# A change to a kernel

A Trainium2 kernel in raw Bass. Each change is traced through the code before it is run; then its result is given, and at the end why.

## The inputs

The reference program's inputs, by name, type and shape:

~~~text
x: float32 [16, 64, 256]
ctx_2048: float32 [16, 64, 256]
mask_BxS2_bk0: bool [16, 64]
g_xattn: float32 [2]
g_ffn: float32 [2]
L0_xattn_w: float32 [256]
L0_xattn_u: float32 [256]
L0_ffn_w_gate_up: float32 [2048, 256]
L0_ffn_w_proj: float32 [256, 1024]
L1_ffn_weight: float32 [256, 256]
L1_ffn_weight_scale: float32 []
L1_ffn_bias: float32 [256]
~~~

## The kernel

This version passes the check below. Parts that the changes do not touch are left out, as marked.

~~~python
from contextlib import ExitStack
import concourse.bass as bass
from concourse import mybir
from concourse.alu_op_type import AluOpType as ALU
ACT = mybir.ActivationFunctionType
AX_X = mybir.AxisListType.X
F32 = mybir.dt.float32
BF16 = mybir.dt.bfloat16
FP16 = mybir.dt.float16
U16 = mybir.dt.uint16
U8 = mybir.dt.uint8
P = 128
LN_EPS = 1e-5
RMS_EPS = 2.0 ** -23
GROUP = 64
HALF_UP = 0.5 + 2.0 ** -9
# ... lines 17 to 23 left out
def gated_blocks(nc, x, ctx_in, mask, g_xattn, g_ffn, w_decay, u_bonus, w_gate_up, w_proj,
                 w_lin, w_lin_scale, b_lin, out):
    B, T, C = x.shape
    H = w_proj.shape[1]
    NTOK = B * T
    TILES = NTOK // P
    CHUNKS = 2
    TPC = TILES // CHUNKS
    CT = TPC * P
    BPC = B // CHUNKS
    CH = C // P
    HT = H // P
    RG = 4
    PAIRS = 6
    GU_PAIRS = 4
    assert (C, T, H, CT) == (256, 64, 1024, 512)
    with ExitStack() as ctx:
        def sb(name, shape, dt=F32):
            return ctx.enter_context(nc.sbuf_tensor(name, shape, dt))
        def sem(name):
            return ctx.enter_context(nc.semaphore(name))
        ps = ctx.enter_context(nc.psum_tensor("ps", [P, 8, 512], F32))
# ... lines 46 to 49 left out
        wgu_raw = sb("wgu_raw", [P, RG, 4, C])
        wp_raw = sb("wp_raw", [P, 2, H])
        wlin_raw = sb("wlin_raw", [P, 2, C])
        wT = sb("wT", [P, PAIRS, 1024], BF16)
        wabs = sb("wabs", [P, PAIRS, 1024], BF16)
        wscale = sb("wscale", [P, PAIRS, 1024], BF16)
        wmask = sb("wmask", [P, 2, 1024], BF16)
        wsign = sb("wsign", [P, 2, 1024], BF16)
        ident = sb("ident", [P, P])
        group_ones = sb("group_ones", [P, P], BF16)
        group_pick = sb("group_pick", [P, 2], BF16)
# ... lines 61 to 68 left out
        wcol = sb("wcol", [P, CH])
        ucol = sb("ucol", [P, CH])
# ... lines 71 to 74 left out
        gates = sb("gates", [P, 4])
        tg = sb("tg", [P, 4])
        dec = sb("dec", [P, CH, CT])
        GR = sb("GR", [P, 2, CHUNKS * CH, BPC, T])
        Gs, R = GR[:, 0, :, :, :], GR[:, 1, :, :, :]
        GV = sb("GV", [P, CHUNKS * CH, BPC, T])
        SV = sb("SV", [P, CHUNKS * CH, CT])
        S1 = sb("S1", [P, CHUNKS * CH, CT])
# ... lines 83 to 89 left out
        gmax = sb("gmax", [P, 2])
        gmax_all = sb("gmax_all", [P, 2])
        prod = sb("prod", [P, 1])
        pexp = sb("pexp", [P, 1])
        pscale = sb("pscale", [P, 1])
        rms_eps = sb("rms_eps", [P, 1])
# ... lines 96 to 115 left out
        wls = sb("wls", [P, 1])
        wl = sb("wl", [P, CH, C])
        wl_parts = sb("wl_parts", [P, 3, CH, C], BF16)
# ... lines 119 to 123 left out
        hhi = wgu_raw.rearrange("p g r c -> p (g r c)").bitcast(FP16).rearrange("p (h j t) -> p h j t", h=CHUNKS, j=HT)
        hlo = GR.rearrange("p g k b t -> p (g k b t)").bitcast(FP16).rearrange("p (h j t) -> p h j t", h=CHUNKS, j=HT)
        qT = S1.rearrange("p (h c) t -> p h c t", h=CHUNKS)
        ET = wp_raw[:, 0, :].rearrange("p (h t) -> p h t", h=CHUNKS)
        wl_res = wp_raw[:, 1, :].rearrange("p (a c o) -> p a c o", a=2, c=CH)
        xqb, xqe = (wmask[:, n, :].rearrange("p (k t) -> p k t", k=2) for n in range(2))
        xqm = wsign[:, 0, :].rearrange("p (k t) -> p k t", k=2)
        xqt = GV[:, 0:2, :, :].rearrange("p k b t -> p k (b t)")
        num = GV
        y = SV
        xn3T = den.rearrange("p (a b) t -> p a (b t)", a=CH)
        xq = wabs[:, 0:2, :]
        res = xs
        in_x = [sem("in_x0"), sem("in_x1")]
        in_ctx = [sem("in_ctx0"), sem("in_ctx1")]
        in_wgu = [sem(f"in_wgu{i}") for i in range(RG)]
# ... lines 140 to 145 stand in the diff
        ident_ready = sem("ident_ready")
        const_ready = sem("const_ready")
# ... lines 148 to 158 left out
        ctxT_ready = sem("ctxT_ready")
        G_ready = sem("G_ready")
# ... lines 161 to 168 left out
        res_ready = [sem(f"res_ready{i}") for i in range(4)]
# ... lines 170 to 176 left out
        wT_ready = sem("wT_ready")
        wabs_ready = sem("wabs_ready")
# ... lines 179 to 184 stand in the diff
        gmax_done = sem("gmax_done")
        pscale_ready = sem("pscale_ready")
        xnT_ps = sem("xnT_ps")
        xhi_ready = sem("xhi_ready")
        xlo_ready = sem("xlo_ready")
# ... lines 190 to 195 left out
        hlo_ready = sem("hlo_ready")
        sqsum_ready = sem("sqsum_ready")
        msq_ps = sem("msq_ps")
        msq_ready = sem("msq_ready")
        rinv_ready = sem("rinv_ready")
        proj_ps = sem("proj_ps")
# ... lines 202 to 214 left out
        wlT_ps = sem("wlT_ps")
        wl_f = sem("wl_f")
        wl_ready = sem("wl_ready")
        resb_ready = sem("resb_ready")
        xq_ready = sem("xq_ready")
# ... lines 220 to 226 stand in the diff
        wgu_t = w_gate_up.rearrange("(g r p) c -> g p r c", g=RG, p=P)
        wp_t = w_proj.rearrange("(d p) h -> p d h", p=P)
# ... lines 229 to 242 stand in the diff
            for s in range(2):
                sp.dma_start(mask_u8[64 * s:64 * s + 64, :, :], mask_t[s].partition_broadcast(64)).then_inc(in_mask, 16)
            for k in range(4):
                sp.wait_ge(fin_ready, k + 1)
                sp.dma_start(out_t[:, 2 * k:2 * k + 2, :], res[:, 2 * k:2 * k + 2, :]).then_inc(out_done, 16)
            sp.wait_ge(out_done, 64)
        @block.gpsimd
        def _(pool):
            own = [0]
            def link(ins):
                own[0] += 1
                ins.then_inc(own_p, 1)
                pool.wait_ge(own_p, own[0])
# ... lines 256 to 263 left out
            pool.memset(Gs[:, :, :, 0:1], 0.0)
            pool.memset(GV[:, :, :, 0:1], 0.0)
            pool.memset(R[:, :, :, 0:1], 1.0).then_inc(edges_ready, 1)
            pool.memset(dec[:, :, :], 1.0).then_inc(dec_0, 1)
            pool.wait_ge(dec_0, 1)
            pool.memset(dec.rearrange("p c (b t) -> p c b t", t=T)[:, :, :, 0:1], 0.0).then_inc(dec_0, 1)
            pool.wait_ge(dec_0, 2)
            pool.wait_ge(decay_exp, 1)
# ... lines 272 to 277 stand in the diff
                link(pool.tensor_scalar(ve[:, k, :], mv[:, k, :, 1], LN_EPS, 1.0, ALU.add, ALU.mult))
                pool.tensor_tensor(rstd[:, k, :], ve[:, k, :], minus_half[:, :], ALU.pow).then_inc(rstd_ready[stage], 1)
            def wkv_out(k):
                pool.wait_ge(Rv_ready, k + 1)
                pool.tensor_tensor(num[:, k, :, :], num[:, k, :, :], SV[:, k, :].rearrange("p (b t) -> p b t", t=T),
                                   ALU.add).then_inc(num_ready, 1)
                pool.wait_ge(num_ready, k + 1)
                pool.wait_ge(inv_ready, k + 1)
                pool.tensor_tensor(y[:, k, :], num[:, k, :, :].rearrange("p b t -> p (b t)"), den[:, k, :],
                                   ALU.mult).then_inc(y_ready, 1)
# ... lines 288 to 300 stand in the diff
            pool.wait_ge(in_bias, 16)
            pool.wait_ge(tg_ready, 1)
            link(pool.tensor_scalar(bias_g[:, :], bias_bc[:, :], tg[:, 3:4], 0.0, ALU.mult, ALU.add))
            def sum_squares(h):
                for j in range(HT):
                    pool.wait_ge(sq_ready, h * HT + j + 1)
                    if j == 0:
                        pool.tensor_scalar(sqsum[:, h, :], sq[:, 0, :], 1.0, 0.0, ALU.mult, ALU.add).then_inc(sqsum_ready, 1)
# ... lines 309 to 315 stand in the diff
                    if h == 1 and j == 2:
                        power(2, 0)
            def rms_power(h):
                pool.wait_ge(msq_ready, h + 1)
                pool.tensor_tensor(rinv[:, h, :], msq[:, h, :], minus_half[:, :], ALU.pow).then_inc(rinv_ready, 1)
            def add_bias(h):
                pool.wait_ge(xn_ready[3], h + 1)
                for i in range(TPC):
                    n = h * TPC + i
                    ins = pool.tensor_tensor(res[:, n, :], res[:, n, :], bias_g[:, :], ALU.add)
                ins.then_inc(resb_ready, 1)
            pool.wait_ge(wl_f, 1)
            pool.tensor_scalar(wl_parts[:, 0, :, :], wl[:, :, :], 1.0, 0.0, ALU.mult, ALU.add).then_inc(wl_ready, 1)
            pool.wait_ge(wl_ready, 1)
            pool.tensor_tensor(wl_res[:, 0, :, :], wl[:, :, :], wl_parts[:, 0, :, :], ALU.subtract).then_inc(wl_ready, 1)
            pool.wait_ge(wl_ready, 2)
            pool.tensor_scalar(wl_parts[:, 1, :, :], wl_res[:, 0, :, :], 1.0, 0.0, ALU.mult, ALU.add).then_inc(wl_ready, 1)
            pool.wait_ge(wl_ready, 3)
            pool.tensor_tensor(wl_parts[:, 2, :, :], wl_res[:, 0, :, :], wl_parts[:, 1, :, :], ALU.subtract).then_inc(wl_ready, 1)
            sum_squares(0)
            sum_squares(1)
            power(3, 0)
            add_bias(0)
            rms_power(1)
            power(2, 1)
            power(3, 1)
            pool.wait_ge(amax_ready, 1)
            pool.partition_all_reduce(amax_all[:, :], amax1[:, :], P, bass.bass_isa.ReduceOp.max).then_inc(amax_done, 1)
# ... lines 344 to 365 stand in the diff
                    k = CH * h + c
                    kps = ps[:, c, :].rearrange("p (b t) -> p b t", t=T)
                    act.wait_ge(kT_ready, k + 1)
                    act.activation(Gs[:, k, :, 1:T], kps[:, :, 0:T - 1], ACT.Exp).then_inc(G_ready, 1)
                    act.activation(R[:, k, :, 1:T], kps[:, :, 1:T], ACT.Exp, bias=bonus[:, c:c + 1]).then_inc(R_ready, 1)
            def invert(k):
                act.wait_ge(den_ready, k + 1)
                act.activation(den[:, k, :], den[:, k, :], ACT.Ln).then_inc(ln_den, 1)
                act.wait_ge(ln_den, k + 1)
                act.activation(den[:, k, :], den[:, k, :], ACT.Exp, scale=-1.0).then_inc(inv_ready, 1)
            def weights_in(p):
                act.wait_ge(wT_ps, p + 1)
                act.activation(wT[:, p, :], ps[:, 4:6, :].rearrange("p a b -> p (a b)"), ACT.Copy).then_inc(wT_ready, 1)
            def scales_in(p):
                act.wait_ge(wsum_ps, p + 1)
                act.activation(wscale[:, p, :], ps[:, 6:8, :].rearrange("p a b -> p (a b)"), ACT.Copy,
                               scale=1.0 / GROUP).then_inc(wsc_raw, 1)
            def xn_high(h):
# ... lines 384 to 404 stand in the diff
            act.preload_act_table_set("silu_and_others")
            def ffn_front(n):
# ... lines 407 to 410 left out
                act.activation(sil[:, b, :], ps[:, 4 + 2 * b, :], ACT.Silu).then_inc(sil_ready, 1)
            def ffn_back(n):
                h, j, b = n // HT, n % HT, n % 2
                act.wait_ge(h_ready, n + 1)
                act.activation(hhi[:, h, j, :], hbuf[:, b, :], ACT.Copy).then_inc(hhi_ready, 1)
# ... lines 416 to 418 left out
            def q_in(h):
                for c in range(CH):
                    act.wait_ge(qT_ps, CH * h + c + 1)
# ... lines 422 to 431 stand in the diff
            act.preload_act_table_set("natural_log_exp_and_others")
            def softmax_exp(h):
# ... lines 434 to 438 left out
            def attn_in(h):
                act.wait_ge(ET_ps, h + 1)
                act.activation(ET[:, h, :], ps[:, 3, :], ACT.Copy).then_inc(ET_ready, 1)
            def xn3_in(h):
                for c in range(CH):
                    act.wait_ge(xn3T_ps, CH * h + c + 1)
                    act.activation(xn3T[:, c, h * CT:(h + 1) * CT], ps[:, 2 + c, :], ACT.Copy).then_inc(xn3T_ready, 1)
# ... lines 446 to 450 left out
            attn_in(1)
# ... lines 452 to 458 stand in the diff
                for c in range(CH):
                    if h > 0:
                        pe.wait_ge(ctxT_ready, CH * (h - 1) + c + 1)
                    for i in range(TPC):
# ... lines 463 to 468 stand in the diff
                    pe.wait_ge(const_ready, 1)
                for c in range(CH):
                    if h > 0:
                        pe.wait_ge(R_ready, CH * (h - 1) + c + 1)
                    for i in range(TPC):
                        pe.matmul(ps[:, c, i * P:(i + 1) * P], xn[:, h * TPC + i, c * P:(c + 1) * P], ident[:, :],
                                  start=(i == 0), stop=False, skip_group_check=True)
                    for part in range(3):
                        mm = pe.matmul(ps[:, c, :], ngparts[0:1, part, c * P:(c + 1) * P], t_row[0:1, :],
                                       start=False, stop=(part == 2), skip_group_check=True)
                    mm.then_inc(kT_ready, 1)
            def weight_transposes(p):
                if p < GU_PAIRS:
                    g = ROW_GROUPS[p]
                    pe.wait_ge(in_wgu[g], 16)
                else:
                    pe.wait_ge(in_wp, 16)
                if p > 0:
                    pe.wait_ge(wT_ready, p)
                for a in range(2):
                    for i in range(4):
                        if p < GU_PAIRS:
                            src = wgu_raw[:, g, i, a * P:(a + 1) * P]
                        else:
                            ht = 4 * (p - GU_PAIRS) + 2 * a + i // 2
                            src = wp_raw[:, i % 2, ht * P:(ht + 1) * P]
                        t = pe.transpose(ps[:, 4 + a, i * P:(i + 1) * P], src, ident[:, :])
                t.then_inc(wT_ps, 1)
            def weight_sums(p):
                pe.wait_ge(wabs_ready, p + 1)
                if p > 0:
                    pe.wait_ge(wsc_raw, p)
                for a in range(2):
                    mm = pe.matmul(ps[:, 6 + a, :], group_ones[:, :], wabs[:, p, a * 512:(a + 1) * 512],
                                   start=True, stop=True)
# ... lines 504 to 514 stand in the diff
                if h > 0:
                    pe.wait_ge(res_ready[1], 2 * h)
                for c in range(CH):
                    pe.wait_ge(y_ready, CH * h + c + 1)
                if h == 0:
                    pe.wait_ge(R_ready, CHUNKS * CH)
                for i in range(TPC):
                    for c in range(CH):
                        o = (i % 2) * C + c * P
                        t = pe.transpose(ps[:, i // 2, o:o + P], y[:, CH * h + c, i * P:(i + 1) * P], ident[:, :])
                    if i % 2:
                        t.then_inc(yT_ready, 1)
            def channel_major(stage, h, ready):
                pe.wait_ge(xn_ready[stage], h + 1)
                for c in range(CH):
                    for i in range(TPC):
                        t = pe.transpose(ps[:, 2 + c, i * P:(i + 1) * P], xn[:, h * TPC + i, c * P:(c + 1) * P],
                                         ident[:, :])
                    t.then_inc(ready, 1)
            def gate_up(n):
                h, j, b = n // HT, n % HT, n % 2
                pe.wait_ge(wq_ready, 2 if j < 4 else 4)
                if n == 0:
                    pe.wait_ge(gmax_ready, 1)
                if n < 2 or n == HT or n == HT + 1:
                    pe.wait_ge(xlo_ready, CH * (h + 1))
                for up in range(2):
                    if n >= 2:
                        if up:
                            pe.wait_ge(h_ready, n - 1)
                        else:
                            pe.wait_ge(sil_ready, n - 1)
                    p = 2 * (j // 4) + up
                    jj = j % 4
                    for c in range(CH):
                        w = wT[:, p, c * 512 + jj * P:c * 512 + (jj + 1) * P]
# ... lines 551 to 569 stand in the diff
                    mm = pe.matmul(ps[:, 2, i:i + 1], sqsum[:, h, i * P:(i + 1) * P], ones_col[:, :],
                                   start=True, stop=True)
                mm.then_inc(msq_ps, 1)
            def scores(h):
                pe.wait_ge(qT_ready, CH * (h + 1))
                for i in range(TPC):
                    for s in range(2):
                        r = h * CT + i * P + 64 * s
                        for c in range(CH):
                            mm = pe.matmul(ps[64 * s:64 * s + 64, 2, i * T:(i + 1) * T],
# ... lines 580 to 582 left out
            def probs_back(h):
                pe.wait_ge(E_ready, 2 * (h + 1))
                for i in range(TPC):
                    t = pe.transpose(ps[:, 3, i * P:(i + 1) * P], E[:, h * TPC + i, :], ident[:, :])
                t.then_inc(ET_ps, 1)
            def attend(h):
                pe.wait_ge(ET_ready, h + 1)
                for i in range(TPC):
                    o = (i % 2) * C
                    mm = pe.matmul(ps[:, i // 2, o:o + C], ET[:, h, i * P:(i + 1) * P], ctx_sb[:, h * TPC + i, :],
# ... lines 593 to 641 stand in the diff
            pe.wait_ge(res_ready[2], 2)
            attend(0)
            pe.wait_ge(msq_ready, 2)
            channel_major(3, 0, xn3T_ps)
            pe.wait_ge(xn3T_ready, CH)
            channel_major(2, 1, qT_ps)
# ... lines 648 to 654 left out
            for k in range(4):
                pe.wait_ge(xq_ready, k + 1)
                for i in range(2):
                    n = 2 * k + i
                    for c in range(CH):
                        for part in range(3):
                            mm = pe.matmul(ps[:, 4 + k, i * C:(i + 1) * C], xq[:, c, n * P:(n + 1) * P],
                                           wl_parts[:, part, c, :], start=(c == 0 and part == 0),
                                           stop=(c == CH - 1 and part == 2))
                mm.then_inc(lin_ps, 1)
        @block.vector
        def _(dve):
            own = [0]
            def step(ins):
                own[0] += 1
                ins.then_inc(own_v, 1)
# ... lines 671 to 676 stand in the diff
                    n = step(dve.bn_stats(stats[:, h, i, :], res[:, h * TPC + i, :]))
                    if i >= 1:
                        after(n - 1 if i == 1 else n - 2)
                        last = step(dve.bn_aggr(mv[:, k, i - 1, :], stats[:, h, i - 1, :]))
                after(last - 1)
                dve.bn_aggr(mv[:, k, TPC - 1, :], stats[:, h, TPC - 1, :]).then_inc(mv_ready[stage], 1)
            def ln_apply(stage, h):
# ... lines 684 to 686 left out
                for i in range(TPC):
                    n = h * TPC + i
# ... lines 689 to 716 stand in the diff
                    if i % 2 == 0:
                        dve.wait_ge(psum_ready, 2 * h + i // 2 + 1)
                    o = (i % 2) * C
                    ins = dve.scalar_tensor_tensor(out=res[:, n, :], in0=ps[:, bank + i // 2, o:o + C],
                                                   scalar=coef(i), in1=res[:, n, :], op0=ALU.mult, op1=ALU.add)
                    if i % 2:
                        ins.then_inc(res_ready[stage], 1)
                dve.wait_ge(res_ready[stage], 2 * h + 2)
            def weights_abs(p):
                dve.wait_ge(wT_ready, p + 1)
                dve.tensor_scalar(wabs[:, p, :].bitcast(U16), wT[:, p, :].bitcast(U16), 0x7FFF, None,
                                  ALU.bitwise_and).then_inc(wabs_ready, 1)
# ... lines 729 to 752 stand in the diff
                    dve.tensor_tensor(xlo[:, h, c, :], ps[:, 2 + c, :], xhi[:, h, c, :], ALU.subtract).then_inc(xlo_ready, 1)
            def ffn_mul(n):
# ... lines 755 to 757 left out
                if n >= 2:
                    dve.wait_ge(sq_ready, n - 1)
                    dve.wait_ge(hlo_ready, n - 1)
# ... lines 761 to 793 left out
            def greatest(h):
                dve.wait_ge(xn_ready[3], h + 1)
                return step(dve.tensor_reduce(amax[:, h:h + 1], xn[:, h * TPC:(h + 1) * TPC, :].rearrange("p i c -> p (i c)"),
                                              AX_X, ALU.max, apply_absolute_value=True))
            dve.memset(group_ones[:, :], 0.0)
            dve.memset(group_pick[:, :], 0.0).then_inc(group_0, 1)
            dve.wait_ge(group_0, 1)
            for s in range(2):
# ... lines 802 to 810 stand in the diff
            dve.wait_ge(guard_rows, 1)
            dve.tensor_copy(ngparts[:, 0, :], ngrow[:, :]).then_inc(guard_rows, 1)
            after(n1)
            dve.tensor_tensor(bonus[:, :], ucol[:, :], guard[:, :], ALU.add)
            dve.wait_ge(guard_rows, 2)
            dve.tensor_tensor(ngres[:, :], ngrow[:, :], ngparts[:, 0, :], ALU.subtract).then_inc(guard_rows, 1)
# ... lines 817 to 819 left out
            dve.tensor_tensor(ngparts[:, 2, :], ngres[:, :], ngparts[:, 1, :], ALU.subtract).then_inc(guard_rows, 1)
            ln_apply(0, 0)
            dve.wait_ge(in_x[1], 16)
            ln_stats(0, 1)
# ... lines 824 to 885 stand in the diff
            attn_out(0)
# ... lines 887 to 955 left out
~~~

## The check

Each version is built for the chip and then run in the instruction-level simulator with its race detector on. The run must end, and the outputs must be finite and agree with the reference within bounds. A version can fail by a data race, a semaphore race, a deadlock, NaN or inf, wrong values, a read of memory that it has not written, or a refusal by the build. The simulator fills memory that was never written with NaN and refuses most reads of bytes that still belong to an earlier tile.

## Change 1, to the kernel above

~~~diff
--- before.py
+++ after.py
@@ -140,6 +140,8 @@
         in_wp = sem("in_wp")
         in_wlin = sem("in_wlin")
         in_cols = sem("in_cols")
+        in_gates = sem("in_gates")
+        in_wls = sem("in_wls")
         in_mask = sem("in_mask")
         in_bias = sem("in_bias")
         ident_0 = sem("ident_0")
@@ -179,6 +181,9 @@
         wsum_ps = sem("wsum_ps")
         wsc_raw = sem("wsc_raw")
         wsc_ready = sem("wsc_ready")
+        wmask_ready = sem("wmask_ready")
+        wsign_ready = sem("wsign_ready")
+        wmag_ready = [sem("wmag_ready_dve"), sem("wmag_ready_pool")]
         wq_ready = sem("wq_ready")
         gmax_ps = sem("gmax_ps")
         gmax_ready = sem("gmax_ready")
@@ -220,7 +225,6 @@
         lin_ps = sem("lin_ps")
         fin_ready = sem("fin_ready")
         out_done = sem("out_done")
-        COLS_DMAS = 8
         x_t = x.rearrange("b t c -> (b t) c").rearrange("(i p) c -> p i c", p=P)
         ctx_t = ctx_in.rearrange("b t c -> (b t) c").rearrange("(i p) c -> p i c", p=P)
         out_t = out.rearrange("b t c -> (b t) c").rearrange("(i p) c -> p i c", p=P)
@@ -229,14 +233,15 @@
         wlin_t = w_lin.rearrange("(o p) i -> p o i", p=P)
         mask_t = mask.rearrange("(i two) m -> two i m", two=2)
         ROW_GROUPS = [0, 2, 1, 3]
+        POOL_PAIRS = (1, 3)
         block = ctx.enter_context(nc.Block())
         @block.sync
         def _(sp):
             for h in range(CHUNKS):
                 sp.dma_start(xs[:, h * TPC:(h + 1) * TPC, :], x_t[:, h * TPC:(h + 1) * TPC, :]).then_inc(in_x[h], 16)
                 sp.dma_start(ctx_sb[:, h * TPC:(h + 1) * TPC, :], ctx_t[:, h * TPC:(h + 1) * TPC, :]).then_inc(in_ctx[h], 16)
-            for g in ROW_GROUPS:
-                sp.dma_start(wgu_raw[:, g, :, :], wgu_t[g]).then_inc(in_wgu[g], 16)
+                for g in ROW_GROUPS[2 * h:2 * h + 2]:
+                    sp.dma_start(wgu_raw[:, g, :, :], wgu_t[g]).then_inc(in_wgu[g], 16)
             sp.dma_start(wp_raw[:, :, :], wp_t).then_inc(in_wp, 16)
             sp.dma_start(wlin_raw[:, :, :], wlin_t).then_inc(in_wlin, 16)
             sp.dma_start(bias_bc[:, :], b_lin.partition_broadcast(P)).then_inc(in_bias, 16)
@@ -272,6 +277,12 @@
             for c in range(CH):
                 pool.tensor_scalar(dec[:, c, :], dec[:, c, :], decay[:, c:c + 1], 0.0, ALU.mult,
                                    ALU.add).then_inc(dec_ready, 1)
+            def quant_there(p):
+                b = p % 2
+                pool.wait_ge(wmask_ready, p + 1)
+                link(pool.tensor_tensor(wmask[:, b, :], wmask[:, b, :], wscale[:, p, :], ALU.mult))
+                link(pool.tensor_tensor(wmask[:, b, :], wmask[:, b, :], wabs[:, p, :], ALU.subtract))
+                pool.tensor_tensor(wmask[:, b, :], wabs[:, p, :], wmask[:, b, :], ALU.add).then_inc(wmag_ready[1], 1)
             def power(stage, h):
                 k = 2 * stage + h
                 pool.wait_ge(mv_ready[stage], h + 1)
@@ -288,13 +299,13 @@
             power(0, 0)
             power(0, 1)
             pool.memset(E[:, :, :], 0.0)
-            for c in range(CH):
-                wkv_out(c)
+            wkv_out(0)
+            wkv_out(1)
+            quant_there(1)
+            power(1, 0)
             pool.wait_ge(gmax_ready, 1)
             pool.partition_all_reduce(gmax_all[:, :], gmax[:, :], P, bass.bass_isa.ReduceOp.max).then_inc(gmax_done, 1)
-            power(1, 0)
-            for c in range(CH):
-                wkv_out(CH + c)
+            quant_there(3)
             pool.wait_ge(in_mask, 32)
             link(pool.tensor_scalar(mask_f[:, :, :], mask_u8[:, :, :], 1.0, 0.0, ALU.mult, ALU.add))
             pool.tensor_scalar(mask_add[:, :, :], mask_f[:, :, :], -1.0, MASKED, ALU.add, ALU.mult).then_inc(const_ready, 1)
@@ -309,7 +320,11 @@
                     else:
                         pool.wait_ge(sqsum_ready, h * HT + j)
                         pool.tensor_tensor(sqsum[:, h, :], sqsum[:, h, :], sq[:, j % 2, :], ALU.add).then_inc(sqsum_ready, 1)
+                    if h == 0 and j == 0:
+                        wkv_out(2)
                     if h == 0 and j == 1:
+                        wkv_out(3)
+                    if h == 0 and j == 4:
                         power(1, 1)
                     if h == 1 and j == 1:
                         rms_power(0)
@@ -344,22 +359,23 @@
             add_bias(1)
         @block.scalar
         def _(act):
-            for c in range(CH):
-                act.dma_start(wcol[:, c:c + 1], w_decay[c * P:(c + 1) * P].unsqueeze(1)).then_inc(in_cols, 16)
-                act.dma_start(ucol[:, c:c + 1], u_bonus[c * P:(c + 1) * P].unsqueeze(1)).then_inc(in_cols, 16)
+            act.dma_start(gates[:, 0:2], g_xattn.partition_broadcast(P)).then_inc(in_gates, 16)
+            act.dma_start(gates[:, 2:4], g_ffn.partition_broadcast(P)).then_inc(in_gates, 16)
+            with nc.allow_non_contiguous_dma(reason="256 channel values onto the partitions"):
+                act.dma_start(wcol[:, :], w_decay.rearrange("(c p) -> p c", p=P)).then_inc(in_cols, 16)
+                act.dma_start(ucol[:, :], u_bonus.rearrange("(c p) -> p c", p=P)).then_inc(in_cols, 16)
             act.dma_start(w_row[:, :], w_decay.rearrange("(a c) -> a c", a=1)).then_inc(in_cols, 16)
-            act.dma_start(gates[:, 0:2], g_xattn.partition_broadcast(P)).then_inc(in_cols, 16)
-            act.dma_start(gates[:, 2:4], g_ffn.partition_broadcast(P)).then_inc(in_cols, 16)
-            act.dma_start(wls[:, :], w_lin_scale.partition_broadcast(P)).then_inc(in_cols, 16)
-            act.wait_ge(in_cols, 16 * COLS_DMAS)
+            act.dma_start(wls[:, :], w_lin_scale.partition_broadcast(P)).then_inc(in_wls, 16)
+            act.wait_ge(in_gates, 32)
             act.activation(tg[:, :], gates[:, :], ACT.Tanh).then_inc(tg_ready, 1)
             act.preload_act_table_set("natural_log_exp_and_others")
             act.wait_ge(cols_ready, 1)
             act.activation(decay[:, :], decay_in[:, :], ACT.Exp).then_inc(decay_exp, 1)
-            def front(h):
+            def front_values(h):
                 for c in range(CH):
                     act.wait_ge(vT_ready, CH * h + c + 1)
                     act.activation(ctxT[:, c, h * CT:(h + 1) * CT], ps[:, 2 + c, :], ACT.Copy).then_inc(ctxT_ready, 1)
+            def front_keys(h):
                 if h == 0:
                     act.wait_ge(edges_ready, 1)
                 for c in range(CH):
@@ -384,21 +400,20 @@
                 for c in range(CH):
                     act.wait_ge(xnT_ps, CH * h + c + 1)
                     act.activation(xhi[:, h, c, :], ps[:, 2 + c, :], ACT.Copy).then_inc(xhi_ready, 1)
-            front(0)
+            front_values(0)
+            front_keys(0)
             weights_in(0)
-            front(1)
+            front_values(1)
             scales_in(0)
             weights_in(1)
-            scales_in(1)
+            front_keys(1)
             invert(0)
-            invert(1)
-            weights_in(2)
-            scales_in(2)
-            weights_in(3)
-            scales_in(3)
-            for p in range(GU_PAIRS, PAIRS):
+            for p in range(2, PAIRS):
                 weights_in(p)
-                scales_in(p)
+                scales_in(p - 1)
+                if p == 2:
+                    invert(1)
+            scales_in(PAIRS - 1)
             xn_high(0)
             invert(2)
             invert(3)
@@ -422,10 +437,10 @@
                     act.activation(qT[:, h, c, :], ps[:, 2 + c, :], ACT.Copy).then_inc(qT_ready, 1)
             for n in range(CHUNKS * HT):
                 ffn_front(n)
-                if n == 4:
-                    xn_high(1)
                 if n >= 1:
                     ffn_back(n - 1)
+                if n == 7:
+                    xn_high(1)
                 if n == HT + 4:
                     q_in(0)
             ffn_back(CHUNKS * HT - 1)
@@ -452,7 +467,7 @@
             xn3_in(1)
         @block.tensor
         def _(pe):
-            def front(h):
+            def front_values(h):
                 pe.wait_ge(in_ctx[h], 16)
                 if h == 0:
                     pe.wait_ge(ident_ready, 1)
@@ -463,6 +478,7 @@
                         t = pe.transpose(ps[:, 2 + c, i * P:(i + 1) * P],
                                          ctx_sb[:, h * TPC + i, c * P:(c + 1) * P], ident[:, :])
                     t.then_inc(vT_ready, 1)
+            def front_keys(h):
                 pe.wait_ge(xn_ready[0], h + 1)
                 if h == 0:
                     pe.wait_ge(guard_rows, 5)
@@ -504,11 +520,11 @@
                 mm.then_inc(wsum_ps, 1)
             def scale_picks():
                 pe.wait_ge(wsc_ready, GU_PAIRS)
-                pe.wait_ge(wsc_raw, PAIRS)
+                pe.wait_ge(ctxT_ready, CHUNKS * CH)
                 for p in range(GU_PAIRS):
                     for q in range(8):
                         n = 2 * (8 * (2 * (p % 2) + p // 2) + q)
-                        mm = pe.matmul(ps[:, 6, n:n + 2], wscale[:, p, q * P:(q + 1) * P], group_pick[:, :],
+                        mm = pe.matmul(ps[:, 2, n:n + 2], wscale[:, p, q * P:(q + 1) * P], group_pick[:, :],
                                        start=True, stop=True)
                 mm.then_inc(gmax_ps, 1)
             def y_back(h):
@@ -551,19 +567,19 @@
                         pe.matmul(ps[:, 4 + 2 * b + up, :], w, xhi[:, h, c, :], start=(c == 0), stop=False)
                         mm = pe.matmul(ps[:, 4 + 2 * b + up, :], w, xlo[:, h, c, :], start=False, stop=(c == CH - 1))
                     mm.then_inc(up_ps if up else gate_ps, 1)
-            def project(h, banks):
-                pe.wait_ge(wq_ready, PAIRS)
-                for i in range(TPC):
-                    o = (i % 2) * C
-                    for j in range(HT):
-                        if i == 0:
-                            pe.wait_ge(hlo_ready, h * HT + j + 1)
-                        wp = wT[:, GU_PAIRS + j // 4, (j % 4) * C:(j % 4 + 1) * C]
-                        for part, first in ((hhi, True), (hlo, False)):
-                            mm = pe.matmul(ps[:, banks + i // 2, o:o + C], part[:, h, j, i * P:(i + 1) * P], wp,
-                                           start=(first and j == 0), stop=(not first and j == HT - 1))
-                    if i % 2:
-                        mm.then_inc(proj_ps, 1)
+            def project(h, i, banks):
+                o = (i % 2) * C
+                if h == 0 and i == 0:
+                    pe.wait_ge(wq_ready, PAIRS)
+                for j in range(HT):
+                    if i == 0:
+                        pe.wait_ge(hlo_ready, h * HT + j + 1)
+                    wp = wT[:, GU_PAIRS + j // 4, (j % 4) * C:(j % 4 + 1) * C]
+                    for part, first in ((hhi, True), (hlo, False)):
+                        mm = pe.matmul(ps[:, banks + i // 2, o:o + C], part[:, h, j, i * P:(i + 1) * P], wp,
+                                       start=(first and j == 0), stop=(not first and j == HT - 1))
+                if i % 2:
+                    mm.then_inc(proj_ps, 1)
             def square_sums(h):
                 pe.wait_ge(sqsum_ready, HT * (h + 1))
                 for i in range(TPC):
@@ -593,49 +609,51 @@
                                    start=True, stop=True)
                     if i % 2:
                         mm.then_inc(att_ps, 1)
-            front(0)
+            front_values(0)
+            front_keys(0)
             weight_transposes(0)
-            front(1)
+            front_values(1)
             pe.wait_ge(group_ready, 1)
-            for p in range(PAIRS):
-                weight_sums(p)
-                if p + 1 < PAIRS:
-                    weight_transposes(p + 1)
+            weight_sums(0)
+            weight_transposes(1)
+            front_keys(1)
+            for p in range(2, PAIRS):
+                weight_transposes(p)
+                weight_sums(p - 1)
+            weight_sums(PAIRS - 1)
             scale_picks()
+            y_back(0)
+            channel_major(1, 0, xnT_ps)
+            for n in range(6):
+                gate_up(n)
+            y_back(1)
+            for n in range(6, HT):
+                gate_up(n)
+            pe.wait_ge(xlo_ready, CH)
+            channel_major(1, 1, xnT_ps)
             pe.wait_ge(in_wlin, 16)
-            pe.wait_ge(ctxT_ready, CHUNKS * CH)
+            pe.wait_ge(xlo_ready, 2 * CH)
             for c in range(CH):
                 for o in range(2):
                     t = pe.transpose(ps[:, 3, c * C + o * P:c * C + (o + 1) * P], wlin_raw[:, o, c * P:(c + 1) * P],
                                      ident[:, :])
             t.then_inc(wlT_ps, 1)
-            y_back(0)
+            gate_up(HT)
+            square_sums(0)
+            pe.wait_ge(res_ready[1], 4)
+            for i in range(TPC):
+                project(0, i, 0)
+                gate_up(HT + 1 + i)
+            pe.wait_ge(msq_ready, 1)
             pe.wait_ge(wl_f, 1)
-            channel_major(1, 0, xnT_ps)
-            for n in range(2):
-                gate_up(n)
-            y_back(1)
-            for n in range(2, 4):
-                gate_up(n)
-            pe.wait_ge(xlo_ready, CH)
-            channel_major(1, 1, xnT_ps)
-            for n in range(4, HT + 2):
-                gate_up(n)
-            pe.wait_ge(res_ready[1], 4)
-            pe.wait_ge(xlo_ready, 2 * CH)
-            square_sums(0)
-            project(0, 0)
-            for n in range(HT + 2, HT + 4):
-                gate_up(n)
-            pe.wait_ge(msq_ready, 1)
             channel_major(2, 0, qT_ps)
-            for n in range(HT + 4, HT + 6):
-                gate_up(n)
+            gate_up(HT + 5)
+            gate_up(HT + 6)
             scores(0)
-            for n in range(HT + 6, 2 * HT):
-                gate_up(n)
+            gate_up(HT + 7)
             pe.wait_ge(h_ready, 2 * HT - 1)
-            project(1, 4)
+            for i in range(TPC):
+                project(1, i, 4)
             pe.wait_ge(sc_read, 1)
             square_sums(1)
             probs_back(0)
@@ -671,6 +689,7 @@
                 return own[0]
             def after(count):
                 dve.wait_ge(own_v, count)
+            flat = "p b t -> p (b t)"
             def ln_stats(stage, h):
                 k = 2 * stage + h
                 for i in range(TPC):
@@ -689,28 +708,38 @@
                     ins = dve.tensor_scalar(xn[:, n, :], res[:, n, :], mv[:, k, i, 0:1], rstd[:, k, i:i + 1],
                                             ALU.subtract, ALU.mult)
                 ins.then_inc(xn_ready[stage], 1)
-            def wkv(k):
+            def wkv_products(k):
                 h, c = k // CH, k % CH
                 v = ctxT[:, c, h * CT:(h + 1) * CT].rearrange("p (b t) -> p b t", t=T)
-                flat = "p b t -> p (b t)"
                 dve.wait_ge(ctxT_ready, k + 1)
+                dve.wait_ge(G_ready, k + 1)
+                return step(dve.tensor_tensor(GV[:, k, :, 1:T], Gs[:, k, :, 1:T], v[:, :, 0:T - 1], ALU.mult))
+            def wkv_weights(k):
+                c = k % CH
                 dve.wait_ge(G_ready, k + 1)
                 if k < CH:
                     dve.wait_ge(dec_ready, c + 1)
-                g = step(dve.tensor_tensor(GV[:, k, :, 1:T], Gs[:, k, :, 1:T], v[:, :, 0:T - 1], ALU.mult))
-                s1 = step(dve.tensor_tensor_scan(S1[:, k, :], dec[:, c, :], Gs[:, k, :, :].rearrange(flat), 0.0,
-                                                 ALU.mult, ALU.add))
-                after(g)
-                sv = step(dve.tensor_tensor_scan(SV[:, k, :], dec[:, c, :], GV[:, k, :, :].rearrange(flat), 0.0,
-                                                 ALU.mult, ALU.add))
+                return step(dve.tensor_tensor_scan(S1[:, k, :], dec[:, c, :], Gs[:, k, :, :].rearrange(flat), 0.0,
+                                                   ALU.mult, ALU.add))
+            def wkv_denominator(k, s1):
                 after(s1)
                 dve.wait_ge(R_ready, k + 1)
                 dve.scalar_tensor_tensor(out=den[:, k, :], in0=R[:, k, :, :].rearrange(flat), scalar=WEIGHT_CAP,
                                          in1=S1[:, k, :], op0=ALU.min, op1=ALU.add).then_inc(den_ready, 1)
+            def wkv_values(k, g):
+                h, c = k // CH, k % CH
+                after(g)
+                sv = step(dve.tensor_tensor_scan(SV[:, k, :], dec[:, c, :], GV[:, k, :, :].rearrange(flat), 0.0,
+                                                 ALU.mult, ALU.add))
                 after(sv)
                 dve.scalar_tensor_tensor(out=num[:, k, :, :].rearrange(flat), in0=R[:, k, :, :].rearrange(flat),
                                          scalar=WEIGHT_CAP, in1=ctxT[:, c, h * CT:(h + 1) * CT], op0=ALU.min,
                                          op1=ALU.mult).then_inc(Rv_ready, 1)
+            def wkv(k):
+                g = wkv_products(k)
+                s1 = wkv_weights(k)
+                wkv_denominator(k, s1)
+                wkv_values(k, g)
             def residual(stage, h, psum_ready, bank, coef):
                 for i in range(TPC):
                     n = h * TPC + i
@@ -729,24 +758,32 @@
             def weights_clip(p):
                 dve.wait_ge(wsc_raw, p + 1)
                 dve.tensor_scalar(wscale[:, p, :], wscale[:, p, :], SCALE_MIN, None, ALU.max).then_inc(wsc_ready, 1)
-            def weights_quant(p):
+            def quant_mask(p):
                 b = p % 2
                 dve.wait_ge(wsc_ready, p + 1)
                 dve.wait_ge(wsum_ps, p + 1)
-                m = step(dve.scalar_tensor_tensor(out=wmask[:, b, :], in0=wscale[:, p, :], scalar=HALF_UP,
-                                                  in1=wabs[:, p, :], op0=ALU.mult, op1=ALU.is_lt))
-                s = step(dve.tensor_scalar(wsign[:, b, :].bitcast(U16), wT[:, p, :].bitcast(U16), 0x8000, None,
-                                           ALU.bitwise_and))
-                after(m)
-                m = step(dve.tensor_tensor(wmask[:, b, :], wmask[:, b, :], wscale[:, p, :], ALU.mult))
-                after(m)
-                m = step(dve.tensor_tensor(wmask[:, b, :], wmask[:, b, :], wabs[:, p, :], ALU.subtract))
-                after(m)
-                m = step(dve.tensor_tensor(wmask[:, b, :], wabs[:, p, :], wmask[:, b, :], ALU.add))
-                after(m)
+                if p >= 2:
+                    dve.wait_ge(wq_ready, p - 1)
+                dve.scalar_tensor_tensor(out=wmask[:, b, :], in0=wscale[:, p, :], scalar=HALF_UP,
+                                         in1=wabs[:, p, :], op0=ALU.mult, op1=ALU.is_lt).then_inc(wmask_ready, 1)
+                dve.tensor_scalar(wsign[:, b, :].bitcast(U16), wT[:, p, :].bitcast(U16), 0x8000, None,
+                                  ALU.bitwise_and).then_inc(wsign_ready, 1)
+            def quant_sign(p):
+                b = p % 2
+                dve.wait_ge(wmag_ready[p in POOL_PAIRS], sum((q in POOL_PAIRS) == (p in POOL_PAIRS) for q in range(p + 1)))
+                dve.wait_ge(wsign_ready, p + 1)
                 dve.tensor_tensor(wT[:, p, :].bitcast(U16), wmask[:, b, :].bitcast(U16), wsign[:, b, :].bitcast(U16),
                                   ALU.bitwise_or).then_inc(wq_ready, 1)
-                dve.wait_ge(wq_ready, p + 1)
+            def quant_here(p):
+                b = p % 2
+                dve.wait_ge(wmask_ready, p + 1)
+                after(step(dve.tensor_tensor(wmask[:, b, :], wmask[:, b, :], wscale[:, p, :], ALU.mult)))
+                after(step(dve.tensor_tensor(wmask[:, b, :], wmask[:, b, :], wabs[:, p, :], ALU.subtract)))
+                dve.tensor_tensor(wmask[:, b, :], wabs[:, p, :], wmask[:, b, :], ALU.add).then_inc(wmag_ready[0], 1)
+            def weights_quant(p):
+                quant_mask(p)
+                quant_here(p)
+                quant_sign(p)
             def xn_low(h):
                 for c in range(CH):
                     dve.wait_ge(xhi_ready, CH * h + c + 1)
@@ -802,9 +839,26 @@
                 dve.memset(group_ones[64 * s:64 * s + 64, 64 * s:64 * s + 64], 1.0)
                 last = dve.memset(group_pick[64 * s:64 * s + 1, s:s + 1], 1.0)
             last.then_inc(group_ready, 1)
+            def gate_up_bound():
+                dve.wait_ge(gmax_ps, 1)
+                dve.tensor_reduce(gmax[:, :], ps[:, 2, 0:64].rearrange("p (g n) -> p g n", g=2), AX_X,
+                                  ALU.max).then_inc(gmax_ready, 1)
+            def power_of_two():
+                dve.wait_ge(gmax_done, 1)
+                after(step(dve.tensor_tensor(prod[:, :], gmax_all[:, 0:1], gmax_all[:, 1:2], ALU.mult)))
+                after(step(dve.tensor_scalar(pexp[:, :].bitcast(mybir.dt.uint32), prod[:, :].bitcast(mybir.dt.uint32),
+                                             0x7F800000, None, ALU.bitwise_and)))
+                after(step(dve.reciprocal(prod[:, :], pexp[:, :])))
+                after(step(dve.tensor_scalar(pscale[:, :], prod[:, :], 0.25, None, ALU.mult)))
+                dve.tensor_scalar(rms_eps[:, :], pscale[:, :], pscale[:, 0:1], RMS_EPS, ALU.mult, ALU.mult)
+            def linear_weight():
+                dve.wait_ge(wlT_ps, 1)
+                dve.wait_ge(in_wls, 16)
+                dve.tensor_scalar(wl[:, :, :].rearrange("p c o -> p (c o)"), ps[:, 3, :], wls[:, 0:1], None,
+                                  ALU.mult).then_inc(wl_f, 1)
             dve.wait_ge(in_x[0], 16)
             ln_stats(0, 0)
-            dve.wait_ge(in_cols, 16 * COLS_DMAS)
+            dve.wait_ge(in_cols, 48)
             n1 = step(dve.tensor_scalar(guard[:, :], wcol[:, :], 0.0, None, ALU.max))
             dve.tensor_scalar(decay_in[:, :], wcol[:, :], 0.0, None, ALU.min).then_inc(cols_ready, 1)
             dve.tensor_scalar(ngrow[:, :], w_row[:, :], -1.0, 0.0, ALU.mult, ALU.min).then_inc(guard_rows, 1)
@@ -824,62 +878,75 @@
             ln_apply(0, 1)
             weights_abs(0)
             wkv(0)
+            weights_clip(0)
+            weights_abs(1)
             wkv(1)
-            weights_clip(0)
-            for p in range(1, GU_PAIRS):
-                weights_abs(p)
-                weights_clip(p)
-            weights_quant(0)
-            for p in range(GU_PAIRS, PAIRS):
-                weights_abs(p)
-                weights_clip(p)
-            dve.wait_ge(wlT_ps, 1)
-            dve.tensor_scalar(wl[:, :, :].rearrange("p c o -> p (c o)"), ps[:, 3, :], wls[:, 0:1], None,
-                              ALU.mult).then_inc(wl_f, 1)
+            weights_clip(1)
+            weights_abs(2)
+            quant_mask(0)
+            quant_mask(1)
+            weights_clip(2)
+            weights_abs(3)
+            quant_here(0)
+            quant_sign(0)
+            weights_clip(3)
+            weights_abs(4)
             residual(1, 0, yT_ready, 0, lambda i: tg[:, 0:1])
             ln_stats(1, 0)
-            dve.wait_ge(gmax_ps, 1)
-            dve.tensor_reduce(gmax[:, :], ps[:, 6, 0:64].rearrange("p (g n) -> p g n", g=2), AX_X,
-                              ALU.max).then_inc(gmax_ready, 1)
+            weights_clip(4)
+            weights_abs(5)
+            quant_sign(1)
             ln_apply(1, 0)
-            weights_quant(1)
-            dve.wait_ge(gmax_done, 1)
-            after(step(dve.tensor_tensor(prod[:, :], gmax_all[:, 0:1], gmax_all[:, 1:2], ALU.mult)))
-            after(step(dve.tensor_scalar(pexp[:, :].bitcast(mybir.dt.uint32), prod[:, :].bitcast(mybir.dt.uint32),
-                                         0x7F800000, None, ALU.bitwise_and)))
-            after(step(dve.reciprocal(prod[:, :], pexp[:, :])))
-            after(step(dve.tensor_scalar(pscale[:, :], prod[:, :], 0.25, None, ALU.mult)))
-            dve.tensor_scalar(rms_eps[:, :], pscale[:, :], pscale[:, 0:1], RMS_EPS, ALU.mult, ALU.mult)
+            gate_up_bound()
+            quant_mask(2)
+            quant_mask(3)
+            weights_clip(5)
             xn_low(0)
-            wkv(2)
-            wkv(3)
-            weights_quant(2)
-            weights_quant(3)
+            power_of_two()
+            s1 = wkv_weights(2)
+            wkv_denominator(2, s1)
+            s1 = wkv_weights(3)
+            wkv_denominator(3, s1)
             for n in range(CHUNKS * HT):
                 ffn_mul(n)
                 if n >= 1:
                     ffn_low(n - 1)
+                if n == 0:
+                    quant_here(2)
+                    quant_sign(2)
                 if n == 1:
+                    quant_sign(3)
+                    wkv_values(2, wkv_products(2))
+                if n == 2:
+                    wkv_values(3, wkv_products(3))
+                if n == 3:
+                    quant_mask(4)
+                if n == 4:
+                    quant_mask(5)
                     residual(1, 1, yT_ready, 0, lambda i: tg[:, 0:1])
+                if n == 5:
                     ln_stats(1, 1)
-                if n == 2:
-                    weights_quant(4)
-                if n == 3:
-                    weights_quant(5)
+                    quant_here(4)
+                    quant_sign(4)
+                if n == 6:
                     ln_apply(1, 1)
-                if n == 5:
+                    quant_here(5)
+                if n == 7:
+                    quant_sign(5)
                     xn_low(1)
-                if n == 6:
+                if n == HT:
+                    linear_weight()
                     dve.wait_ge(const_ready, 2)
                     dve.tensor_reduce(valid[:, :], mask_f[:, :, :], AX_X, ALU.max)
                 if n == HT + 1:
                     mean_square(0)
-                if n == HT + 2:
+                if n == HT + 3:
                     ffn_out(0, 0)
+                if n == HT + 4:
                     ln_stats(2, 0)
-                if n == HT + 3:
+                if n == HT + 5:
                     ln_apply(2, 0)
-                if n == HT + 6:
+                if n == HT + 7:
                     softmax_in(0)
             ffn_low(CHUNKS * HT - 1)
             softmax_out(0)
~~~

### Trace

1. Hunks in order.
- Semaphores: adds `in_gates`, `in_wls`, `wmask_ready`, `wsign_ready`, `wmag_ready[2]`; drops `COLS_DMAS`; adds `POOL_PAIRS = (1, 3)`.
- SP: interleaves the `wgu_raw` loads with the x and ctx loads.
- Pool: adds `quant_there` (`wmask`, `wscale`, `wabs`); moves `wkv_out(2)`, `wkv_out(3)` and `power(1, 1)` into `sum_squares(0)`.
- ACT: small loads regrouped on `in_gates`, `in_cols`, `in_wls`; `front` split in two; `weights_in`, `scales_in` and `invert` reordered; `xn_high(1)` moved to n == 7.
- PE: `front` split; `scale_picks` moved from bank 6 to bank 2; `project` cut per i; main order redone.
- DVE: `wkv` split into four; `weights_quant` split into `quant_mask`, `quant_here`, `quant_sign`; main order redone.

2. Small loads. `in_cols` is now raised by `wcol`, `ucol` and `w_row`: 3 × 16 = 48, and DVE has `dve.wait_ge(in_cols, 48)`. `in_gates` gets 2 × 16 = 32 and ACT waits for 32 before the Tanh. `in_wls` gets 16, and `linear_weight` waits for 16 before reading `wls`. The `(c p) -> p c` view puts channel c*128+p at `[p, c]`, as the two removed column loads did. The strided last dimension stands inside `allow_non_contiguous_dma`. Counts and values agree.

3. Quantisation counters. `quant_sign(p)` waits on the class count: DVE pairs 0, 2, 4, 5 give 1, 2, 3, 4; Pool pairs 1, 3 give 1, 2. Each `wmag_ready` entry has one incrementing engine. `wq_ready` is raised on DVE only, in pair order 0 to 5. `wmask[:, p % 2]` is reused in `quant_mask(p)` behind `wait_ge(wq_ready, p - 1)`: pair 2 waits for 1, pair 3 for 2, pair 5 for 4. That releases exactly the earlier owner of the half.

4. Does `quant_there(1)` read finished `wscale[:, 1]` and `wabs[:, 1]`? It waits `wmask_ready` 2, raised by `quant_mask(1)`, which itself waits `wsc_ready` 2 (`weights_clip(1)`). The clip waited `wsc_raw` 2, which ACT raised after `wsum_ps` 2, which PE raised after `wabs_ready` 2. Its three Pool steps are chained by `link`. Ordered.

5. Opening of the queues, run by hand. PE: `front_values(0)`, `front_keys(0)`, `weight_transposes(0)`, `front_values(1)`, then `weight_sums(0)`, `weight_transposes(1)`, `front_keys(1)`. ACT: `front_values(0)`, `front_keys(0)`, `weights_in(0)`, `front_values(1)`, `scales_in(0)`, `weights_in(1)`, `front_keys(1)`. `weight_sums(0)` needs `wabs_ready` 1, which DVE gives right after `ln_apply(0, 1)`. `weight_transposes(1)` needs `wT_ready` 1, from `weights_in(0)`. The two sequences match, and banks 4 to 7 are handed over by `wT_ready` and `wsc_raw`.

6. Middle trips: can the weight pipeline keep moving? PE repeats `weight_transposes(p)`, `weight_sums(p - 1)`; ACT repeats `weights_in(p)`, `scales_in(p - 1)`.
- p = 2: PE `weight_sums(1)` needs `wabs_ready` 2; DVE issues `weights_abs(1)` before `wkv(1)`. ACT raises `wsc_raw` 2, so `weights_clip(1)` passes. `invert(1)` needs `den_ready` 2, from `wkv(1)`, already issued.
- p = 3: `weight_sums(2)` needs 3; `weights_abs(2)` follows `weights_clip(1)`. `weights_clip(2)` then gets `wsc_raw` 3.
- p = 4: `weight_sums(3)` needs 4; `weights_abs(3)` precedes `quant_here(0)`. `weights_clip(3)` gets `wsc_raw` 4.
- p = 5: `weight_sums(4)` needs 5; `weights_abs(4)` follows `weights_clip(3)`, with `wT_ready` 5 from `weights_in(4)`.
So far every wait has a producer already ahead of it.

7. Last trip: who gives `weight_sums(PAIRS - 1)` its input? It begins `pe.wait_ge(wabs_ready, p + 1)`, that is 6. Only `weights_abs` increments `wabs_ready`, once a call; calls 0 to 4 make 5. The sixth is `weights_abs(5)`. In the new DVE order it stands here:
`weights_abs(4)`, `residual(1, 0, yT_ready, 0, ...)`, `ln_stats(1, 0)`, `weights_clip(4)`, `weights_abs(5)`.
So DVE must first pass the residual.

8. What does that residual wait for? At i = 0, h = 0: `dve.wait_ge(psum_ready, 2 * h + i // 2 + 1)` with `psum_ready = yT_ready`, so value 1. `yT_ready` is raised in `y_back` by `t.then_inc(yT_ready, 1)`. PE calls `y_back(0)` after `scale_picks()`, which comes after `weight_sums(PAIRS - 1)`. An earlier call was looked for: the printed start of the PE stream, from `front_values(0)` on, has none.

9. The cycle closes: PE in `weight_sums(5)` holds at `wabs_ready >= 6` with the value at 5; DVE in `residual(1, 0)` holds at `yT_ready >= 1` with the value at 0. Each producer lies behind the other's wait in its own instruction stream. The Trainium skill's overview gives each engine its own instruction stream and program counter, synchronised only by semaphores, so neither stream can skip ahead. In the old order DVE ran `weights_abs` for pairs 4 and 5 before `residual(1, 0, ...)`; the move lost that.

10. Could the other engines free it? ACT, after `weights_in(5)` and `scales_in(4)`, stands in `scales_in(5)` at `wsum_ps` 6, which PE has not raised. Pool passes `quant_there(1)` and stands in `power(1, 0)` at `mv_ready[1]`, which `ln_stats(1, 0)` on DVE would raise. Neither writes `wabs_ready` or `yT_ready`. The cycle does not depend on timing.

11. Remaining places, briefly. `scale_picks` in bank 2 waits `ctxT_ready` 4, so the four ACT reads of banks 2 and 3 are finished; `wsc_ready` 4 covers the clipped scales. `project` keeps its `wq_ready` 6 wait at h = 0, i = 0, and PE order covers the rest. All this lies after the stop.

12. Weighing: no unordered access turned up in the part that runs before the stop; steps 2 to 6 close on named waits. The mutual wait between `weight_sums(5)` and `residual(1, 0)` is met on every schedule. The forecast is that the kernel stops with PE, DVE, ACT and Pool all waiting, before any output is stored.

Verdict before the run: it deadlocks (chance of passing: 3 in 100).

### Result

The version deadlocked.

~~~text
DeadlockException: Deadlock detected!
simulate(): machine quiescent with 41 timeline(s) still parked — deadlock:
  core 0 I-120: parked on SemWait { wait: SyncWait { sync_type: semaphore, id: 144, ant_name: Some("mv_ready1"), wait_mode: sem_ge_imm, wait_value: Some(1), wait_reg: None }, receive_overhead_ns: 35 }
  core 0 I-1286: parked on SemWait { wait: SyncWait { sync_type: semaphore, id: 138, ant_name: Some("yT_ready"), wait_mode: sem_ge_imm, wait_value: Some(1), wait_reg: None }, receive_overhead_ns: 7 }
[cut]
~~~

## Trying a fix

Step 9 found the printed fault: DVE holds at `yT_ready` 1, Pool at `mv_ready1` 1; the message is cut before PE. `weights_abs(5)` must precede `residual(1, 0)`. Same slip later: Pool's `wl_f` before `sum_squares(0)`, DVE's `ln_apply(2, 0)` behind `gate_up(13)`. Bank 2 also needs `gmax_ready`.

~~~diff
--- before.py
+++ after.py
@@ -340,4 +340,5 @@
                     ins = pool.tensor_tensor(res[:, n, :], res[:, n, :], bias_g[:, :], ALU.add)
                 ins.then_inc(resb_ready, 1)
+            sum_squares(0)
             pool.wait_ge(wl_f, 1)
             pool.tensor_scalar(wl_parts[:, 0, :, :], wl[:, :, :], 1.0, 0.0, ALU.mult, ALU.add).then_inc(wl_ready, 1)
@@ -348,5 +349,4 @@
             pool.wait_ge(wl_ready, 3)
             pool.tensor_tensor(wl_parts[:, 2, :, :], wl_res[:, 0, :, :], wl_parts[:, 1, :, :], ALU.subtract).then_inc(wl_ready, 1)
-            sum_squares(0)
             sum_squares(1)
             power(3, 0)
@@ -624,4 +624,5 @@
             scale_picks()
             y_back(0)
+            pe.wait_ge(gmax_ready, 1)
             channel_major(1, 0, xnT_ps)
             for n in range(6):
@@ -892,8 +893,8 @@
             weights_clip(3)
             weights_abs(4)
+            weights_abs(5)
             residual(1, 0, yT_ready, 0, lambda i: tg[:, 0:1])
             ln_stats(1, 0)
             weights_clip(4)
-            weights_abs(5)
             quant_sign(1)
             ln_apply(1, 0)
@@ -945,5 +946,4 @@
                 if n == HT + 4:
                     ln_stats(2, 0)
-                if n == HT + 5:
                     ln_apply(2, 0)
                 if n == HT + 7:
~~~

`weights_abs(5)` needs only `wT_ready` 6, reachable before `weight_sums(5)`. Pool now runs `wkv_out(2)` and `wkv_out(3)` before waiting for `wl_f`, so `y_back(1)` can proceed. `ln_apply(2, 0)` feeds `channel_major(2, 0)` without `gate_up(13)`, and `gmax_ready` guards the read of bank 2. All increment counts stay. The risk lies in left-out waits of `ffn_mul`, `ffn_back` and `ln_apply`, which likely fit this order. Chance of passing: 77 in 100.

The patched version passed the check.

The patched version passed; it was not run on a chip. It cures the cycle by moving `weights_abs(5)`; no run tested the other hunks alone, and the one for `ln_apply(2, 0)` rests on left-out waits of `ffn_mul`. Pool's `wl_parts` work now follows all of `sum_squares(0)`, and `ln_apply(2, 0)` loses its one-tile distance from `ln_stats(2, 0)`. For bank 2, `gate_up_bound()` before `ln_apply(1, 0)` should serve too, since `channel_major(1, 0, xnT_ps)` waits for `xn_ready[1]`; that was not run.

## Why change 1 failed

The rule, from the code and the overview page: each engine follows its own stream, joined only by semaphores, so a wait is met only if nothing ahead of its producer depends on that wait. A chip would hang as well (not run).

The printed lines show a second cycle. Before the change `wkv_out(2)` and `wkv_out(3)` ran ahead of Pool's `wl_f` wait. The change put them into `sum_squares(0)`, behind it, while the source of `wl_f` moved behind `y_back(1)`, which needs their `y_ready`.

A third likely stood in the loop: `ln_apply(2, 0)` ran at n == HT + 3, with `gate_up(11)` issued before `channel_major(2, 0, qT_ps)`; now it ran at n == HT + 5, with `gate_up(13)` after it.

Bank 2 was exposed as well. The maximum was read from bank 6, first rewritten in `gate_up(1)`, behind the `gmax_ready` wait of `gate_up(0)`. In bank 2 the next writer is `channel_major(1, 0, xnT_ps)`, ahead of that wait.

The trace in hindsight. The forecast was right, and steps 7 to 9 decided it. One detail of step 1 is false: `power(1, 1)` already stood in `sum_squares(0)`, at j == 1, and the change only moves it to j == 4; the verdict does not rest on it. Step 11 ended its look early. It checked the readers of bank 2 before `scale_picks` but not the next writer after it, and it missed the cycle through `wl_f` and `y_ready`, which the printed lines show; the patched version has neither. The result settles that the run stops in a deadlock. The printed part of the message names neither PE's `wabs_ready` wait nor ACT's `wsum_ps` wait, so those positions rest on the code.

To carry over. When calls are reordered on several engine streams, take each wait in the new order, find the call that makes its last increment, and check that nothing ahead of that call waits on work behind the first wait. After one cycle is found, repeat this for the other moved waits. When a result moves to another bank, look for the next writer of that bank too.
